# A change to a kernel

A Trainium2 kernel in raw Bass. Each change is traced through the code before it is run; then its result is given, and at the end why.

## The inputs

From the reference program:

~~~python
kernel_name = 'mk_adj_preln_d1_adj_r2_6c73da'
_drawn_inputs = setup_inputs
def setup_inputs(seed: int=0):
    np.random.seed(seed)
    _w = jnp.asarray
    def _rec_inputs():
        import jax
        import jax.numpy as jnp
        _gk = jax.random.key(seed)
        x = -0.0005207 + 1.001 * jax.random.normal(jax.random.fold_in(_gk, 1), (16, 512, 128), jnp.float32)
        _a = jax.random.bernoulli(jax.random.fold_in(_gk, 2), 0.03125, (16, 512, 512))
        _a = jnp.logical_or(_a, jnp.swapaxes(_a, -1, -2))
        _a = jnp.logical_or(_a, jnp.eye(512, dtype=bool))
        _af = _a.astype(jnp.float32)
        _af = _af * jax.random.uniform(jax.random.fold_in(_gk, 3), (16, 512, 512), jnp.float32, 0.05, 1)
        adj = _af
        return (x, adj)
    x, adj = _rec_inputs()
    def _L0_gnn_setup():
        import jax, jax.numpy as jnp
        import numpy as np
        B, N, F = (8, 512, 128)
        OUT, REL = (128, 16)
        NADJ = 7
        key = jax.random.key(seed)
        k0, k1, k2, k3, k4 = jax.random.split(key, 5)
        features = jax.random.normal(k0, (B, N, F), dtype=jnp.float32)
        A1 = jax.random.uniform(k1, (B, N, N), dtype=jnp.float32)
        A2 = jax.random.uniform(k2, (B, N, N), dtype=jnp.float32)
        W = jax.random.normal(k3, (NADJ, F + REL, OUT), dtype=jnp.float32) * 0.05
        W_edges = jnp.ones((NADJ, REL), dtype=jnp.float32)
        b = jax.random.uniform(k4, (N, OUT), dtype=jnp.float32, minval=-0.05, maxval=0.05)
        return {'features': features, 'A1': A1, 'A2': A2, 'W': W, 'W_edges': W_edges, 'b': b}
    _L0_gnn_all = _L0_gnn_setup()
    _L0_gnn_in = {k: v for k, v in _L0_gnn_all.items() if k in ('W', 'W_edges', 'b')}
    del _L0_gnn_all
    return {'x': x, 'adj': adj, 'L0_gnn_W': _L0_gnn_in['W'], 'L0_gnn_W_edges': _L0_gnn_in['W_edges'], 'L0_gnn_b': _L0_gnn_in['b']}
def setup_inputs(seed=0):
    import zlib
    import numpy as np
    out = dict(_drawn_inputs(seed))
    spreads = {'L0_gnn_W_edges': (1.0, 0.2)}
    factors = {'L0_gnn_b': 8.0}
    for name, (base, spread) in spreads.items():
        noise = np.random.default_rng([zlib.crc32(name.encode()), seed]).standard_normal(out[name].shape)
        drawn = base * np.exp(spread * noise) if base else spread * noise
        out[name] = jnp.asarray(drawn.astype(out[name].dtype))
    for name, factor in factors.items():
        out[name] = (out[name] * factor).astype(out[name].dtype)
    return out
~~~

## The kernel

This version passes the check below. Parts that the changes do not touch are left out, as marked.

~~~python
from contextlib import ExitStack
import concourse.bass as bass
from concourse import mybir
def gnn_layer(nc, x, adj, W, W_edges, bias, out):
    fp32 = mybir.dt.float32
    fp32r = mybir.dt.float32r
    ALU = mybir.AluOpType
    ACT = mybir.ActivationFunctionType
    B, N, F = x.shape
    R, FE, O = W.shape
    REL = FE - F
    P = 128
    C = N // P
    EPS = 1e-5
    WARM = 8
    FWD, BWD, EYE = (0, 1), (3, 4), (2, 5, 6)
    ORDER = (*EYE, *FWD, *BWD)
    PLACE = {r: i for i, r in enumerate(ORDER)}
    W_EYE = len(EYE)
    BANK = {EYE[0]: 0, EYE[1]: 1, FWD[0]: 2, FWD[1]: 0, BWD[0]: 2, BWD[1]: 0, EYE[2]: 1}
    S = 2 * C
    Q = 32
    G = P // Q
    PAIRS = B // 2
    HALF = N // 2
    ctx = ExitStack()
    with ctx:
        def sb(name, shape, dt=fp32):
            return ctx.enter_context(nc.sbuf_tensor(name, shape, dt))
        def bank(name):
            return ctx.enter_context(nc.psum_tensor(name, [P, N], fp32))
        def sem(name):
            return ctx.enter_context(nc.semaphore(name))
        def pair(make, name, *args):
            return [make(f"{name}{q}", *args) for q in range(2)]
# ... lines 36 to 38 left out
        w_hi = sb("w_hi", [P, R, O], fp32r)
        w_lo = sb("w_lo", [P, R, O], fp32r)
# ... lines 41 to 60 left out
        ht_hi = pair(sb, "ht_hi", [P, N], fp32r)
        ht_lo = pair(sb, "ht_lo", [P, N], fp32r)
# ... lines 63 to 73 left out
        bwd_hi = sb("bwd_hi", [P, N], fp32r)
        bwd_lo = sb("bwd_lo", [P, N], fp32r)
# ... lines 76 to 78 left out
        at_ps = pair(bank, "at_ps")
        turn_ps = bank("turn_ps")
        fwd_ps = bank("fwd_ps")
        bwd_ps = bank("bwd_ps")
        rel_ps = [bank(f"rel_ps{i}") for i in range(3)]
        sums_dram = [nc.dram_tensor(f"sums_dram{q}", [S, P], fp32, kind="Internal").ap() for q in range(2)]
        def is_batch(b, n):
            return isinstance(b, int) and b == n
        def by_pe(b, i):
            return i < C - 1 or is_batch(b, 0) or is_batch(b, 1)
        def at_from(b, i):
            if not by_pe(b, i):
                return at_last
            return rel_ps[i] if isinstance(b, int) and b == 0 and i < 2 else at_ps[i % 2]
# ... lines 93 to 110 left out
        a_lo_ready = [sem(f"a_lo_ready{j}") for j in range(C)]
        a_turned = [sem(f"a_turned{i}") for i in range(C)]
        at_hi_ready = [sem(f"at_hi_ready{i}") for i in range(C)]
        at_lo_ready = [sem(f"at_lo_ready{i}") for i in range(C)]
        sums_turned, sum_rows_ready = sem("sums_turned"), sem("sum_rows_ready")
        xb_ready = sem("xb_ready")
        fwd_done, fwd_hi_ready, fwd_lo_ready = sem("fwd_done"), sem("fwd_hi_ready"), sem("fwd_lo_ready")
        bwd_done, bwd_hi_ready, bwd_lo_ready = sem("bwd_done"), sem("bwd_hi_ready"), sem("bwd_lo_ready")
        filled = {r: sem(f"filled{r}") for r in (*FWD, *BWD)}
        rel_done = [sem(f"rel_done{r}") for r in range(R)]
        joined = [sem(f"joined{r}") for r in range(R)]
        best_turned, out_ready = sem("best_turned"), sem("out_ready")
        half_filled, half_done, half_joined, half_stored = (
            sem(s) for s in ("half_filled", "half_done", "half_joined", "half_stored"))
        half_turned, half_out_ready = pair(sem, "half_turned"), pair(sem, "half_out_ready")
        def wait(eng, semaphore, count):
            if not isinstance(count, int) or count > 0:
                eng.wait_ge(semaphore, count)
        def after(k, q):
            return (k, 1) if q == 0 else (k + 1, 0)
        def before(k, q):
            return (k, 0) if q == 1 else (k - 1, 1)
        def rel_bank(b, r):
            return rel_ps[2] if isinstance(b, int) and b == 0 and r == EYE[1] else rel_ps[BANK[r]]
        def later_batches(eng, step):
            step(0, 1, 2)
            with eng.Fori(1, PAIRS - 1) as k:
                step(k, 0, 2)
                step(k, 1, 2)
            step(PAIRS - 1, 0, 1)
            step(PAIRS - 1, 1, 0)
        def by_blocks(nodes):
            return nodes.rearrange("(c n) (g f) -> g n c f", n=Q, f=Q)
        def store_half(queue, half, blocks):
            cols = slice(half * HALF, (half + 1) * HALF)
            queue.wait_ge(half_out_ready[half], 1)
            for g in blocks:
                queue.dma_start(by_blocks(out[B - 1, cols, :])[g],
                                o_sb[1][g * Q:(g + 1) * Q, cols].rearrange("n (c f) -> n c f", f=Q)
                                ).then_inc(half_stored, 16)
        block = ctx.enter_context(nc.Block())
        @block.sync
        def _(sp):
            def load_x(k, q):
                sp.dma_start(x_sb[q][:], x[2 * k + q, :, :].rearrange("(j p) f -> p j f", p=P)).then_inc(x_loaded[q], 16)
            def load_by_blocks(to, nodes, loaded):
                for g in range(G):
                    sp.dma_start(to[g * Q:(g + 1) * Q, :].rearrange("n (c f) -> n c f", f=Q),
                                 by_blocks(nodes)[g]).then_inc(loaded, 16)
            def store_by_blocks(nodes, held, stored):
                for g in range(G):
                    sp.dma_start(by_blocks(nodes)[g],
                                 held[g * Q:(g + 1) * Q, :].rearrange("n (c f) -> n c f", f=Q)).then_inc(stored, 16)
            def load_a(k, q, j):
                sp.dma_start(a_sb[q][:, j, :], adj[2 * k + q, j * P:(j + 1) * P, :]).then_inc(a_loaded[q][j], 16)
            def reload_x(k, q):
                sp.wait_ge(h_ready, 2 * k + q + 1)
                load_x(k + 1, q)
            def load_xp(k, q):
                wait(sp, xb_ready, 2 * k + q - 1)
                load_by_blocks(xp_sb[q], x[2 * k + q, :, :], xp_loaded[q])
            def reload_a(k, q):
                b = 2 * k + q
                sp.wait_ge(a_turned[C - 2], b + 1)
                if is_batch(b, 0) or is_batch(b, 1):
                    sp.wait_ge(first_turned, b + 1)
                for first in range(0, C, 2):
                    sp.wait_ge(a_lo_ready[first], b + 1)
                    sp.wait_ge(a_lo_ready[first + 1], b + 1)
                    sp.dma_start(a_sb[q][:, first:first + 2, :],
                                 adj[2 * k + 2 + q, first * P:(first + 2) * P, :].rearrange("(j p) m -> p j m", p=P)
                                 ).then_inc(a_loaded[q][first + 1], 16)
            def load_a_blocks(k, q):
                b = 2 * k + q
                wait(sp, a_turned[C - 1], b - 3)
                load_by_blocks(a_blocks[q], adj[b, :, (C - 1) * P:], a_blocks_loaded[q])
            def store_sums(k, q):
                sp.wait_ge(sum_rows_ready, 2 * k + q + 1)
                sp.dma_start(sums_dram[q][:, :], sum_rows[q][:]).then_inc(sums_stored[q], 16)
            def spread_sums(k, q):
                sp.wait_ge(sums_stored[q], 16 * (k + 1))
                sp.dma_start(sum_all[q][:].rearrange("p t n -> p (t n)"),
                             sums_dram[q].rearrange("s p -> (s p)").unsqueeze(0).to_broadcast([P, 2 * N])
                             ).then_inc(sums_spread[q], 16)
            def store(k, q):
                sp.wait_ge(out_ready, 2 * k + q + 1)
                store_by_blocks(out[2 * k + q, :, :], o_sb[q], out_stored[q])
            def load_w(relations, loaded):
                n = len(relations)
                first, place = relations[0], PLACE[relations[0]]
                sp.dma_start(w_sb[:, place:place + n, :],
                             W[first:first + n, 0:F, :].rearrange("r f o -> f r o")).then_inc(loaded, 16)
            def first_steps():
                load_x(0, 0)
                load_a(0, 0, 1)
                load_a(0, 0, 3)
                sp.wait_ge(a_loaded[0][0], 16)
                load_x(0, 1)
                load_w(EYE[:1], w_loaded)
                load_w(EYE[1:], w_loaded)
                for j in range(C):
                    load_a(0, 1, j)
                load_w(FWD, w_rest_loaded)
                load_w(BWD, w_rest_loaded)
                reload_x(0, 0)
                reload_a(0, 0)
                store_sums(0, 0)
                load_a_blocks(1, 0)
                spread_sums(0, 0)
                reload_x(0, 1)
                load_by_blocks(bias_sb, bias, bias_loaded)
                load_xp(0, 0)
                load_a_blocks(1, 1)
                load_xp(0, 1)
                store_sums(0, 1)
                reload_a(0, 1)
                spread_sums(0, 1)
            def step(k, q, more):
                if more:
                    reload_x(k, q)
                    load_xp(k, q)
                    load_a_blocks(k + 1, q)
                store_sums(k, q)
                if more:
                    reload_a(k, q)
                spread_sums(k, q)
                store(k - 1, q)
                if not more:
                    load_xp(k, q)
            first_steps()
            with sp.Fori(1, PAIRS - 1) as k:
                step(k, 0, True)
                step(k, 1, True)
            step(PAIRS - 1, 0, False)
            step(PAIRS - 1, 1, False)
            store(PAIRS - 1, 0)
            for half in range(2):
                store_half(sp, half, range(0, G // 2))
            sp.wait_ge(out_stored[0], G * 16 * PAIRS)
            sp.wait_ge(out_stored[1], G * 16 * (PAIRS - 1))
            sp.wait_ge(half_stored, 2 * G * 16)
        @block.gpsimd
        def _(pool):
            def reciprocal_std(k, q):
                b = 2 * k + q
                pool.wait_ge(mean_var_ready, b + 1)
                wait(pool, h_ready, b - 1)
                pool.tensor_tensor(var_eps[q][:], mean_var[q][:, :, 1], eps[:], ALU.add)
                pool.tensor_tensor(neg_mean[q][:], mean_var[q][:, :, 0], minus_one[:], ALU.mult).then_inc(ve_ready, 1)
                pool.wait_ge(ve_ready, b + 1)
                pool.tensor_tensor(rstd[q][:], var_eps[q][:], minus_half[:], ALU.pow).then_inc(rstd_ready, 1)
                pool.wait_ge(rstd_ready, b + 1)
                pool.tensor_tensor(shift[q][:], neg_mean[q][:], rstd[q][:], ALU.mult).then_inc(shift_ready, 1)
            def split_a(k, q, j):
                b = 2 * k + q
                pool.wait_ge(a_hi_ready[j], b + 1)
                wait(pool, bwd_done, b - 1)
                pool.tensor_tensor(a_lo[q][:, j, :], a_sb[q][:, j, :], a_hi[q][:, j, :].bitcast(fp32),
                                   ALU.subtract).then_inc(a_lo_ready[j], 1)
            def split_h(k, q):
                b = 2 * k + q
                pool.wait_ge(h_hi_ready, b + 1)
                wait(pool, fwd_done, b - 1)
                wait(pool, bwd_done, b - 1)
                pool.tensor_tensor(h_lo[q][:], h_sb[q][:], h_hi[q][:].bitcast(fp32),
                                   ALU.subtract).then_inc(h_lo_ready, 1)
            def add_bias(k, q):
                b = 2 * k + q
                pool.wait_ge(xp_loaded[q], G * 16 * (k + 1))
                wait(pool, out_ready, b - 1)
                pool.tensor_tensor(xb_sb[q][:], xp_sb[q][:], bias_sb[:], ALU.add).then_inc(xb_ready, 1)
            def finish(k, q):
                b = 2 * k + q
                pool.wait_ge(best_turned, b + 1)
                pool.wait_ge(xb_ready, b + 1)
                wait(pool, out_stored[q], G * 16 * k)
                pool.tensor_tensor(o_sb[q][:], turned[q][:], xb_sb[q][:], ALU.add).then_inc(out_ready, 1)
            def split_w(n, places):
                pool.wait_ge(w_hi_ready, n + 1)
                pool.tensor_tensor(w_lo[:, places, :], w_sb[:, places, :], w_hi[:, places, :].bitcast(fp32),
                                   ALU.subtract).then_inc(w_lo_ready, 1)
            def first_step():
                ahead = (0, 1)
                split_a(0, 0, 2)
                split_a(0, 0, 3)
                reciprocal_std(*ahead)
                split_w(0, slice(0, W_EYE))
                split_h(*ahead)
            def step(k, q, left):
                if is_batch(2 * k + q, 1):
                    split_w(1, slice(W_EYE, R))
                    reciprocal_std(*after(k, q))
                    split_a(k, q, 0)
                    split_a(k, q, 1)
                    split_a(k, q, 2)
                    split_a(k, q, 3)
                    pool.wait_ge(bias_loaded, G * 16)
                else:
                    if left:
                        reciprocal_std(*after(k, q))
                    split_a(k, q, 2)
                    split_a(k, q, 3)
                    finish(k - 1, q)
                add_bias(*before(k, q))
                if left:
                    ahead = after(k, q)
                    split_h(*ahead)
                    split_a(*ahead, 0)
                    split_a(*ahead, 1)
            pool.memset(ident[:], 0.0).then_inc(ident_zeroed, 1)
            pool.memset(minus_half[:], -0.5)
            pool.memset(eps[:], EPS)
            pool.memset(minus_one[:], -1.0).then_inc(consts_ready, 1)
            pool.wait_ge(ident_zeroed, 1)
            pool.affine_select(out=ident[:], in_=ident[:], compare_op=ALU.not_equal, fill=1.0, base=0,
                               pattern=[[-1, P]], channel_multiplier=1).then_inc(ident_ready, 1)
            pool.wait_ge(consts_ready, 1)
            pool.wait_ge(ve_ready, 1)
            pool.tensor_tensor(rstd[0][:], var_eps[0][:], minus_half[:], ALU.pow).then_inc(rstd_ready, 1)
            first_step()
            later_batches(pool, step)
            add_bias(PAIRS - 1, 1)
            finish(PAIRS - 1, 0)
            pool.wait_ge(half_turned[0], 1)
            pool.wait_ge(xb_ready, B)
            pool.wait_ge(out_stored[1], G * 16 * (PAIRS - 1))
            pool.tensor_tensor(o_sb[1][:, 0:HALF], turned[1][:, 0:HALF], xb_sb[1][:, 0:HALF],
                               ALU.add).then_inc(half_out_ready[0], 1)
        @block.scalar
        def _(act):
            def round_a(k, q, j):
                b = 2 * k + q
                act.wait_ge(a_loaded[q][j if isinstance(k, int) and k == 0 else j // 2 * 2 + 1], 16 * (k + 1))
                wait(act, bwd_done, b - 1)
                wait(act, sums_turned, b - 1)
                act.activation(a_hi[q][:, j, :], a_sb[q][:, j, :], ACT.Copy,
                               accum_out=sums[q][:, 0, j:j + 1]).then_inc(a_hi_ready[j], 1)
            def round_at(k, q, i):
                b = 2 * k + q
                if i < C - 1:
                    act.wait_ge(a_turned[i], b + 1)
                elif by_pe(b, i):
                    act.wait_ge(first_turned, b + 1)
                else:
                    act.wait_ge(a_turned[i], b - 1)
                wait(act, fwd_done, b - 1)
                wait(act, sums_turned, b - 1)
                act.activation(at_hi[q][:, i, :], at_from(b, i)[:], ACT.Copy,
                               accum_out=sums[q][:, 1, i:i + 1]).then_inc(at_hi_ready[i], 1)
            def normalise(k, q):
                b = 2 * k + q
                act.wait_ge(x_loaded[q], 16 * (k + 1))
                act.wait_ge(shift_ready, b + 1)
                wait(act, h_lo_ready, b - 1)
                wait(act, h_turned, b - 1)
                for j in range(C):
                    last = act.activation(h_sb[q][:, j, :], x_sb[q][:, j, :], ACT.Relu,
                                          bias=shift[q][:, j:j + 1], scale=rstd[q][:, j:j + 1])
                last.then_inc(h_ready, 1)
            def round_ht(k, q):
                b = 2 * k + q
                act.wait_ge(h_turned, b + 1)
                wait(act, rel_done[EYE[-1]], b - 1)
                act.activation(ht_hi[q][:], turn_ps[:], ACT.Copy).then_inc(ht_hi_ready, 1)
            def round_fwd(k, q):
                b = 2 * k + q
                act.wait_ge(fwd_done, b + 1)
                wait(act, rel_done[FWD[-1]], b)
                act.activation(fwd_hi[:], fwd_ps[:], ACT.Copy).then_inc(fwd_hi_ready, 1)
            def round_bwd(k, q):
                b = 2 * k + q
                act.wait_ge(bwd_done, b + 1)
                wait(act, rel_done[BWD[-1]], b)
                act.activation(bwd_hi[:], bwd_ps[:], ACT.Copy).then_inc(bwd_hi_ready, 1)
            def take_sums(k, q, turned_ps=turn_ps):
                act.wait_ge(sums_turned, 2 * k + q + 1)
                wait(act, sums_stored[q], 16 * k)
                act.activation(sum_rows[q][:], turned_ps[0:S, 0:P], ACT.Copy).then_inc(sum_rows_ready, 1)
            def fill(k, q, r, to, after_it, cols=slice(0, N)):
                act.wait_ge(sums_spread[q], 16 * (k + 1))
                act.activation(to[:, cols], sum_all[q][:, 0 if r in FWD else 1, cols], ACT.Copy,
                               scale=c_col[:, r:r + 1]).then_inc(after_it, 1)
            def join_first(k, q):
                b = 2 * k + q
                r = ORDER[0]
                act.wait_ge(rel_done[r], b + 1)
                wait(act, best_turned, b - 1)
                act.activation(best[q][:], rel_bank(b, r)[:], ACT.Identity,
                               bias=c_col[:, r:r + 1]).then_inc(joined[r], 1)
            def round_w(places):
                act.activation(w_hi[:, places, :], w_sb[:, places, :], ACT.Copy).then_inc(w_hi_ready, 1)
            def first_step():
                ahead = (0, 1)
                act.wait_ge(w_loaded, 2 * 16)
                round_w(slice(0, W_EYE))
                take_sums(0, 0, rel_ps[1])
                round_at(*ahead, 0)
                round_at(*ahead, 1)
                normalise(*ahead)
                round_fwd(0, 0)
                act.wait_ge(c_ready, 1)
                join_first(0, 0)
                round_at(*ahead, 2)
                round_ht(*ahead)
                act.wait_ge(w_rest_loaded, 2 * 16)
                round_w(slice(W_EYE, R))
                round_at(*ahead, 3)
                round_a(*ahead, 0)
                round_a(*ahead, 1)
            def step(k, q, left):
                b = 2 * k + q
                prev = before(k, q)
                second = is_batch(b, 1)
                if not second:
                    round_at(k, q, 2)
                    round_at(k, q, 3)
                join_first(k, q)
                if not second:
                    take_sums(k, q)
                if second:
                    act.wait_ge(joined[EYE[1]], b)
                else:
                    act.wait_ge(joined[BWD[0]], b - 1)
                fill(*prev, FWD[0], rel_ps[BANK[FWD[0]]], filled[FWD[0]])
                act.wait_ge(joined[EYE[0]], b + 1)
                fill(*prev, FWD[1], rel_ps[BANK[FWD[1]]], filled[FWD[1]])
                if left:
                    ahead = after(k, q)
                    normalise(*ahead)
                if second:
                    round_bwd(*prev)
                    round_a(k, q, 2)
                    round_a(k, q, 3)
                act.wait_ge(joined[FWD[0]], b)
                fill(*prev, BWD[0], rel_ps[BANK[BWD[0]]], filled[BWD[0]])
                if left:
                    round_at(*ahead, 0)
                    if second:
                        take_sums(k, q, rel_ps[1])
                else:
                    round_fwd(k, q)
                act.wait_ge(joined[FWD[1]], b)
                fill(*prev, BWD[1], rel_ps[BANK[BWD[1]]], filled[BWD[1]])
                if left:
                    round_at(*ahead, 1)
                    round_ht(*ahead)
                    round_fwd(k, q)
                    for j in range(C):
                        round_a(*ahead, j)
                    round_bwd(k, q)
# ... lines 461 to 467 left out
            def normalise_chunk(j):
                act.activation(h_sb[0][:, j, :], x_sb[0][:, j, :], ACT.Relu, bias=shift[0][:, j:j + 1],
                               scale=rstd[0][:, j:j + 1]).then_inc(h_ready if j == C - 1 else h0_ready, 1)
            round_a(0, 0, 0)
            round_a(0, 0, 1)
            act.wait_ge(x_loaded[0], 16)
            act.wait_ge(shift_ready, 1)
            for j in range(C):
                normalise_chunk(j)
            round_a(0, 0, 2)
            round_a(0, 0, 3)
            for i in range(C):
                round_at(0, 0, i)
            round_ht(0, 0)
            first_step()
            later_batches(act, step)
            k, q = PAIRS - 1, 1
            act.wait_ge(joined[BWD[0]], B - 1)
            fill(k, q, FWD[0], rel_ps[BANK[FWD[0]]], filled[FWD[0]])
            act.wait_ge(joined[BWD[1]], B - 1)
            fill(k, q, FWD[1], rel_ps[BANK[FWD[1]]], filled[FWD[1]])
            act.wait_ge(fwd_lo_ready, B)
            fill(k, q, BWD[0], fwd_ps, filled[BWD[0]])
            round_bwd(k, q)
            act.wait_ge(joined[EYE[2]], B)
            fill(k, q, BWD[1], rel_ps[BANK[EYE[2]]], half_filled, slice(0, HALF))
            act.wait_ge(bwd_lo_ready, B)
            fill(k, q, BWD[1], bwd_ps, filled[BWD[1]], slice(HALF, N))
            for half in range(2):
                store_half(act, half, range(G // 2, G))
        @block.vector
        def _(dve):
            def moments(k, q):
                dve.wait_ge(x_loaded[q], 16 * (k + 1))
                for j in range(C):
                    last = dve.bn_stats(stats[q][:, j, :], x_sb[q][:, j, :])
                last.then_inc(bn_done, 1)
            def mean_and_variance(q):
                for j in range(C):
                    last = dve.bn_aggr(mean_var[q][:, j, :], stats[q][:, j, :])
                last.then_inc(mean_var_ready, 1)
            def turn_a_blocks(k, q):
                b = 2 * k + q
                dve.wait_ge(a_blocks_loaded[q], G * 16 * k)
                if not is_batch(b, 2):
                    dve.wait_ge(at_lo_ready[C - 1], b)
                dve.transpose(at_last[:], a_blocks[q][:]).then_inc(a_turned[C - 1], 1)
            def round_h(k, q):
                b = 2 * k + q
                dve.wait_ge(h_ready, b + 1)
                wait(dve, fwd_done, b - 1)
                wait(dve, bwd_done, b - 1)
                dve.tensor_copy(h_hi[q][:], h_sb[q][:]).then_inc(h_hi_ready, 1)
            def split_at(k, q, i):
                b = 2 * k + q
                dve.wait_ge(at_hi_ready[i], b + 1)
                wait(dve, fwd_done, b - 1)
                dve.tensor_tensor(at_lo[q][:, i, :], at_from(b, i)[:], at_hi[q][:, i, :].bitcast(fp32),
                                  ALU.subtract).then_inc(at_lo_ready[i], 1)
            def split_ht(k, q):
                b = 2 * k + q
                dve.wait_ge(ht_hi_ready, b + 1)
                wait(dve, rel_done[EYE[-1]], b - 1)
                dve.tensor_tensor(ht_lo[q][:], turn_ps[:], ht_hi[q][:].bitcast(fp32),
                                  ALU.subtract).then_inc(ht_lo_ready, 1)
            def split_fwd(k, q):
                dve.wait_ge(fwd_hi_ready, 2 * k + q + 1)
                dve.tensor_tensor(fwd_lo[:], fwd_ps[:], fwd_hi[:].bitcast(fp32),
                                  ALU.subtract).then_inc(fwd_lo_ready, 1)
            def split_bwd(k, q):
                dve.wait_ge(bwd_hi_ready, 2 * k + q + 1)
                dve.tensor_tensor(bwd_lo[:], bwd_ps[:], bwd_hi[:].bitcast(fp32),
                                  ALU.subtract).then_inc(bwd_lo_ready, 1)
            def join(k, q, r, held=None):
                b = 2 * k + q
                held = rel_bank(b, r) if held is None else held
                dve.wait_ge(rel_done[r], b + 1)
                dve.wait_ge(joined[ORDER[ORDER.index(r) - 1]], b + 1)
                if r in EYE:
                    dve.scalar_tensor_tensor(out=best[q][:], in0=held[:], scalar=c_col[:, r:r + 1],
                                             in1=best[q][:], op0=ALU.add, op1=ALU.max).then_inc(joined[r], 1)
                else:
                    dve.tensor_tensor(best[q][:], held[:], best[q][:], ALU.max).then_inc(joined[r], 1)
            def turn_best(k, q):
                b = 2 * k + q
                dve.wait_ge(joined[ORDER[-1]], b + 1)
                wait(dve, out_ready, b - 1)
                dve.transpose(turned[q][:], best[q][:]).then_inc(best_turned, 1)
            def first_step():
                ahead = (0, 1)
                dve.wait_ge(own_relation_ready, 1)
                dve.wait_ge(wedge_loaded, 16)
                dve.tensor_tensor(wedge_cols[:], wedge[:].to_broadcast([R * REL, R]), own_relation[:],
                                  ALU.mult).then_inc(wedge_cols_ready, 1)
                split_at(*ahead, 0)
                split_at(*ahead, 1)
                dve.wait_ge(c_multiplied, 1)
                dve.tensor_copy(c_col[:], turn_ps[:, 0:R]).then_inc(c_ready, 1)
                moments(1, 0)
                round_h(*ahead)
                split_fwd(0, 0)
                dve.wait_ge(bn_done, 3)
                mean_and_variance(0)
                split_at(*ahead, 2)
                split_ht(*ahead)
                join(0, 0, EYE[1])
                join(0, 0, EYE[2])
                split_at(*ahead, 3)
            def step(k, q, left):
                b = 2 * k + q
                prev = before(k, q)
                if not is_batch(b, 1):
                    split_at(k, q, 2)
                    split_at(k, q, 3)
                split_bwd(*prev)
                join(k, q, EYE[1])
                if left:
                    ahead = after(k, q)
                    turn_a_blocks(*ahead)
                join(*prev, FWD[0])
                if left:
                    round_h(*ahead)
                join(*prev, FWD[1])
                if left:
                    split_at(*ahead, 0)
                else:
                    split_fwd(k, q)
                if left > 1:
                    moments(k + 1, q)
                join(*prev, BWD[0])
                if left > 1:
                    dve.wait_ge(bn_done, b + 3)
                if left:
                    split_at(*ahead, 1)
                if left > 1:
                    mean_and_variance(q)
                if left:
                    split_fwd(k, q)
                join(*prev, BWD[1])
                if left:
                    split_ht(*ahead)
                else:
                    turn_best(*prev)
                join(k, q, EYE[2])
                if left:
                    turn_best(*prev)
            dve.memset(warm[:].bitcast(fp32), 0.0).then_inc(warm_zeroed, 1)
            dve.wait_ge(ident_ready, 1)
            dve.tensor_reduce(own_relation[:], ident[0:R * REL, 0:R * REL].rearrange("p (r d) -> p r d", d=REL),
                              mybir.AxisListType.X, ALU.add).then_inc(own_relation_ready, 1)
            moments(0, 0)
            dve.wait_ge(bn_done, 1)
            mean_and_variance(0)
            dve.wait_ge(mean_var_ready, 1)
            dve.wait_ge(consts_ready, 1)
            dve.tensor_tensor(var_eps[0][:], mean_var[0][:, :, 1], eps[:], ALU.add).then_inc(ve_ready, 1)
            def split_a(j):
                dve.wait_ge(a_hi_ready[j], 1)
                dve.tensor_tensor(a_lo[0][:, j, :], a_sb[0][:, j, :], a_hi[0][:, j, :].bitcast(fp32),
                                  ALU.subtract).then_inc(a_lo_ready[j], 1)
            def round_h_chunk(j):
                last = j == C - 1
                dve.wait_ge(h_ready if last else h0_ready, 1 if last else j + 1)
                dve.tensor_copy(h_hi[0][:, j, :], h_sb[0][:, j, :]).then_inc(h_hi_ready if last else h0_hi_ready, 1)
            def split_h_chunk(j):
                last = j == C - 1
                dve.wait_ge(h_hi_ready if last else h0_hi_ready, 1 if last else j + 1)
                dve.tensor_tensor(h_lo[0][:, j, :], h_sb[0][:, j, :], h_hi[0][:, j, :].bitcast(fp32),
                                  ALU.subtract).then_inc(h_lo_ready if last else h0_lo_ready, 1)
            split_a(0)
            dve.wait_ge(rstd_ready, 1)
# ... lines 639 to 641 left out
            for j in range(C):
                round_h_chunk(j)
                split_h_chunk(j)
            moments(0, 1)
            dve.wait_ge(bn_done, 2)
            mean_and_variance(1)
            for i in range(C):
                split_at(0, 0, i)
            split_ht(0, 0)
            first_step()
            later_batches(dve, step)
            k, q = PAIRS - 1, 1
            split_bwd(k, q)
            join(k, q, FWD[0])
            join(k, q, FWD[1])
            join(k, q, BWD[0], fwd_ps)
            dve.wait_ge(joined[BWD[0]], B)
            dve.wait_ge(out_ready, B - 2)
            for half, (held, done, count) in enumerate(((rel_ps[BANK[EYE[2]]], half_done, 1),
                                                        (bwd_ps, rel_done[BWD[1]], B))):
                cols = slice(half * HALF, (half + 1) * HALF)
                dve.wait_ge(done, count)
                dve.tensor_tensor(best[q][:, cols], held[:, cols], best[q][:, cols], ALU.max).then_inc(half_joined, 1)
                dve.wait_ge(half_joined, half + 1)
                dve.transpose(turned[q][:, cols], best[q][:, cols]).then_inc(half_turned[half], 1)
            cols = slice(HALF, N)
            dve.wait_ge(half_turned[1], 1)
            dve.wait_ge(xb_ready, B)
            dve.wait_ge(out_stored[1], G * 16 * (PAIRS - 1))
            dve.tensor_tensor(o_sb[q][:, cols], turned[q][:, cols], xb_sb[q][:, cols], ALU.add).then_inc(half_out_ready[1], 1)
        @block.tensor
        def _(pe):
            def turn_a(k, q, i):
                b = 2 * k + q
                if i == 0:
                    for j in range(C) if isinstance(k, int) and k == 0 else (1, 3):
                        pe.wait_ge(a_loaded[q][j], 16 * (k + 1))
                if i >= 2:
                    pe.wait_ge(at_lo_ready[i - 2], b + 1)
                elif i == 0:
                    pe.wait_ge(at_lo_ready[2], b)
                else:
                    pe.wait_ge(at_lo_ready[C - 1 if is_batch(b, 1) or is_batch(b, 2) else 1], b)
                for j in range(C):
                    last = pe.transpose(at_from(b, i)[:, j * P:(j + 1) * P], a_sb[q][:, j, i * P:(i + 1) * P], ident[:])
                last.then_inc(first_turned if i == C - 1 else a_turned[i], 1)
            def turn_h(k, q):
                b = 2 * k + q
                pe.wait_ge(h_ready, b + 1)
                wait(pe, ht_lo_ready, b)
                if not any(is_batch(b, n) for n in range(3)):
                    pe.wait_ge(sum_rows_ready, b)
                for j in range(C):
                    last = pe.transpose(turn_ps[:, j * P:(j + 1) * P], h_sb[q][:, j, :], ident[:])
                last.then_inc(h_turned, 1)
            def turn_sums(k, q, to=turn_ps):
                b = 2 * k + q
                pe.wait_ge(a_hi_ready[C - 1], b + 1)
                pe.wait_ge(at_hi_ready[C - 1], b + 1)
                if is_batch(b, 0):
                    pe.wait_ge(at_lo_ready[1], 1)
                else:
                    pe.wait_ge(ht_lo_ready, b + 1)
                pe.transpose(to[0:S, 0:P], sums[q][:].rearrange("p t c -> p (t c)"), ident[:]).then_inc(sums_turned, 1)
            def passes(out, w_hi_, w_lo_, m_hi, m_lo, start, stop, onto=False):
                pe.matmul(out, w_hi_, m_hi, start=start, stop=False, skip_group_check=onto)
                pe.matmul(out, w_hi_, m_lo, start=False, stop=False, skip_group_check=onto)
                return pe.matmul(out, w_lo_, m_hi, start=False, stop=stop, skip_group_check=onto)
            def bwd(k, q, j):
                b = 2 * k + q
                if isinstance(b, int) and b == 0 and j < C - 1:
                    pe.wait_ge(h0_hi_ready, j + 1)
                    pe.wait_ge(h0_lo_ready, j + 1)
                elif j == 0 or (isinstance(b, int) and b == 0):
                    pe.wait_ge(h_hi_ready, b + 1)
                    pe.wait_ge(h_lo_ready, b + 1)
                if j == 0:
                    wait(pe, bwd_lo_ready, b)
                pe.wait_ge(a_hi_ready[j], b + 1)
                pe.wait_ge(a_lo_ready[j], b + 1)
                last = passes(bwd_ps[:], h_hi[q][:, j, :], h_lo[q][:, j, :], a_hi[q][:, j, :], a_lo[q][:, j, :],
                              j == 0, j == C - 1)
                if j == C - 1:
                    last.then_inc(bwd_done, 1)
            def fwd(k, q, i):
                b = 2 * k + q
                if i == 0:
                    pe.wait_ge(h_hi_ready, b + 1)
                    pe.wait_ge(h_lo_ready, b + 1)
                    wait(pe, fwd_lo_ready, b)
                pe.wait_ge(at_hi_ready[i], b + 1)
                pe.wait_ge(at_lo_ready[i], b + 1)
                last = passes(fwd_ps[:], h_hi[q][:, i, :], h_lo[q][:, i, :], at_hi[q][:, i, :], at_lo[q][:, i, :],
                              i == 0, i == C - 1)
                if i == C - 1:
                    last.then_inc(fwd_done, 1)
            def eye(k, q, r):
                b = 2 * k + q
                if r == EYE[0]:
                    pe.wait_ge(ht_hi_ready, b + 1)
                    pe.wait_ge(ht_lo_ready, b + 1)
                    if is_batch(b, 1):
                        pe.wait_ge(joined[EYE[0]], 1)
                    else:
                        wait(pe, joined[BWD[1]], b - 1)
                elif r == EYE[1]:
                    wait(pe, joined[EYE[2]], b)
                else:
                    if is_batch(b, 0) or is_batch(b, 1):
                        pe.wait_ge(sum_rows_ready, b + 1)
                    if not is_batch(b, 0):
                        pe.wait_ge(joined[EYE[1]], b + 1)
                passes(rel_bank(b, r)[:], w_hi[:, PLACE[r], :], w_lo[:, PLACE[r], :], ht_hi[q][:], ht_lo[q][:],
                       True, True).then_inc(rel_done[r], 1)
            def along(k, q, r, to=None):
                b = 2 * k + q
                to = rel_ps[BANK[r]] if to is None else to
                pe.wait_ge(filled[r], b + 1)
                if is_batch(b, 0):
                    pe.wait_ge(w_hi_ready, 2)
                    pe.wait_ge(w_lo_ready, 2)
                if r in FWD:
                    hi, lo = fwd_hi, fwd_lo
                    pe.wait_ge(fwd_hi_ready, b + 1)
                    pe.wait_ge(fwd_lo_ready, b + 1)
                else:
                    hi, lo = bwd_hi, bwd_lo
                    pe.wait_ge(bwd_hi_ready, b + 1)
                    pe.wait_ge(bwd_lo_ready, b + 1)
                passes(to[:], w_hi[:, PLACE[r], :], w_lo[:, PLACE[r], :], hi[:], lo[:], False, True, onto=True).then_inc(rel_done[r], 1)
            def first_step():
                ahead = (0, 1)
                bwd(0, 0, 0)
                bwd(0, 0, 1)
                turn_h(0, 0)
                bwd(0, 0, 2)
                fwd(0, 0, 0)
                bwd(0, 0, 3)
                turn_sums(0, 0, rel_ps[1])
                turn_a(*ahead, 0)
                turn_a(*ahead, 1)
                fwd(0, 0, 1)
                fwd(0, 0, 2)
                pe.wait_ge(we_loaded, 16)
                pe.wait_ge(wedge_cols_ready, 1)
                pe.wait_ge(ht_lo_ready, 1)
                pe.matmul(turn_ps[:, 0:R], we_sb[:], wedge_cols[:], start=True, stop=True).then_inc(c_multiplied, 1)
                fwd(0, 0, 3)
                pe.wait_ge(w_hi_ready, 1)
                pe.wait_ge(w_lo_ready, 1)
                eye(0, 0, EYE[0])
                turn_a(*ahead, 2)
                pe.wait_ge(c_ready, 1)
                turn_h(*ahead)
                turn_a(*ahead, 3)
                eye(0, 0, EYE[1])
                eye(0, 0, EYE[2])
            def step(k, q, left):
                b = 2 * k + q
                ahead, prev = after(k, q), before(k, q)
                fwd(k, q, 0)
                eye(k, q, EYE[0])
                fwd(k, q, 1)
                if not is_batch(b, 1):
                    turn_sums(k, q)
                eye(k, q, EYE[1])
                fwd(k, q, 2)
                along(*prev, FWD[0])
                fwd(k, q, 3)
                along(*prev, FWD[1])
                if left:
                    turn_a(*ahead, 0)
                    turn_a(*ahead, 1)
                    turn_h(*ahead)
                if is_batch(b, 1):
                    pe.wait_ge(joined[EYE[1]], b + 1)
                    turn_sums(k, q, rel_ps[1])
                bwd(k, q, 0)
                along(*prev, BWD[0])
                bwd(k, q, 1)
                along(*prev, BWD[1])
                bwd(k, q, 2)
                eye(k, q, EYE[2])
                bwd(k, q, 3)
                if left:
                    turn_a(*ahead, 2)
            pe.wait_ge(warm_zeroed, 1)
            for _ in range(WARM):
                pe.matmul(rel_ps[2][:], warm[:, 0:P], warm[:], start=True, stop=True)
            pe.wait_ge(ident_ready, 1)
            for j in range(C):
                pe.wait_ge(a_loaded[0][j], 16)
                for i in range(C):
                    last = pe.transpose(at_from(0, i)[:, j * P:(j + 1) * P], a_sb[0][:, j, i * P:(i + 1) * P], ident[:])
                    if j == C - 1:
                        last.then_inc(first_turned if i == C - 1 else a_turned[i], 1)
            first_step()
            later_batches(pe, step)
            k, q = PAIRS - 1, 1
            along(k, q, FWD[0])
            along(k, q, FWD[1])
            along(k, q, BWD[0], fwd_ps)
            r = BWD[1]
            for half, (to, ready, count, done) in enumerate(((rel_ps[BANK[EYE[2]]], half_filled, 1, half_done),
                                                             (bwd_ps, filled[r], B, rel_done[r]))):
                cols = slice(half * HALF, (half + 1) * HALF)
                pe.wait_ge(ready, count)
                passes(to[:, cols], w_hi[:, PLACE[r], :], w_lo[:, PLACE[r], :], bwd_hi[:, cols], bwd_lo[:, cols],
                       False, True, onto=True).then_inc(done, 1)
_INS = ["x", "adj", "L0_gnn_W", "L0_gnn_W_edges", "L0_gnn_b"]
def kernel(**inputs):
    import numpy as np
    import concourse.bacc as bacc
    from concourse import mybir
    from concourse.bass_utils import run_bass_kernel_spmd
    nc = bacc.Bacc("TRN2", target_bir_lowering=False, num_devices=1)
    arrays, args = {}, []
    for name in _INS:
        a = np.ascontiguousarray(inputs[name])
        arrays[f"in_{name}"] = a
        args.append(nc.dram_tensor(f"in_{name}", a.shape, mybir.dt.from_np(a.dtype), kind="ExternalInput").ap())
    out = nc.dram_tensor("out", inputs["x"].shape, mybir.dt.float32, kind="ExternalOutput").ap()
    gnn_layer(nc, *args, out)
    r = run_bass_kernel_spmd(nc, [arrays], core_ids=[0])
    return r.results[0]["out"]
~~~

## The check

Each version is built for the chip and then run in the instruction-level simulator with its race detector on. The run must end, and the outputs must be finite and agree with the reference within bounds. A version can fail by a data race, a semaphore race, a deadlock, NaN or inf, wrong values, a read of memory that it has not written, or a refusal by the build. The simulator fills memory that was never written with NaN and refuses most reads of bytes that still belong to an earlier tile. The race detector takes semaphore waits and drains, with what follows from them, as order. Queue order serves between TensorE's matmuls and transposes, except in the row-tile case below; on another engine it does not order a compute instruction's write after an earlier compute instruction's read, whatever the distance. It also counts as data races, when nothing orders them, two engines on one PSUM bank and 32-partition quadrant, reads included; two matmuls from different row tiles of one tiling mode into one bank and quadrant; and two Pool instructions in which different Q7 cores both read or both write the same 16 partitions, the cores being counted from each operand's start partition. A wait on an engine's compute instruction covers its earlier compute instructions. Most reads of SBUF or PSUM bytes last written under another tensor's name are refused, padding included.

## Change 1, to the kernel above

~~~diff
--- before.py
+++ after.py
@@ -120,8 +120,9 @@
         rel_done = [sem(f"rel_done{r}") for r in range(R)]
         joined = [sem(f"joined{r}") for r in range(R)]
         best_turned, out_ready = sem("best_turned"), sem("out_ready")
-        half_filled, half_done, half_joined, half_stored = (
-            sem(s) for s in ("half_filled", "half_done", "half_joined", "half_stored"))
+        half_hi_ready, half_lo_ready = pair(sem, "half_hi_ready"), pair(sem, "half_lo_ready")
+        half_filled, half_done = pair(sem, "half_filled"), pair(sem, "half_done")
+        half_joined, half_stored = sem("half_joined"), sem("half_stored")
         half_turned, half_out_ready = pair(sem, "half_turned"), pair(sem, "half_out_ready")
         def wait(eng, semaphore, count):
             if not isinstance(count, int) or count > 0:
@@ -141,6 +142,8 @@
             step(PAIRS - 1, 1, 0)
         def by_blocks(nodes):
             return nodes.rearrange("(c n) (g f) -> g n c f", n=Q, f=Q)
+        def half_bank(half):
+            return rel_ps[BANK[EYE[1]]] if half == 0 else at_ps[0]
         def store_half(queue, half, blocks):
             cols = slice(half * HALF, (half + 1) * HALF)
             queue.wait_ge(half_out_ready[half], 1)
@@ -228,15 +231,14 @@
             def step(k, q, more):
                 if more:
                     reload_x(k, q)
-                    load_xp(k, q)
+                load_xp(k, q)
+                if more:
                     load_a_blocks(k + 1, q)
                 store_sums(k, q)
                 if more:
                     reload_a(k, q)
                 spread_sums(k, q)
                 store(k - 1, q)
-                if not more:
-                    load_xp(k, q)
             first_steps()
             with sp.Fori(1, PAIRS - 1) as k:
                 step(k, 0, True)
@@ -329,8 +331,8 @@
             pool.tensor_tensor(rstd[0][:], var_eps[0][:], minus_half[:], ALU.pow).then_inc(rstd_ready, 1)
             first_step()
             later_batches(pool, step)
+            finish(PAIRS - 1, 0)
             add_bias(PAIRS - 1, 1)
-            finish(PAIRS - 1, 0)
             pool.wait_ge(half_turned[0], 1)
             pool.wait_ge(xb_ready, B)
             pool.wait_ge(out_stored[1], G * 16 * (PAIRS - 1))
@@ -482,17 +484,21 @@
             first_step()
             later_batches(act, step)
             k, q = PAIRS - 1, 1
+            act.wait_ge(fwd_lo_ready, B)
+            fill(k, q, BWD[0], fwd_ps, filled[BWD[0]])
+            act.wait_ge(joined[EYE[1]], B)
+            fill(k, q, BWD[1], half_bank(0), half_filled[0], slice(0, HALF))
             act.wait_ge(joined[BWD[0]], B - 1)
             fill(k, q, FWD[0], rel_ps[BANK[FWD[0]]], filled[FWD[0]])
+            act.wait_ge(at_lo_ready[2], B)
+            fill(k, q, BWD[1], half_bank(1), half_filled[1], slice(HALF, N))
             act.wait_ge(joined[BWD[1]], B - 1)
             fill(k, q, FWD[1], rel_ps[BANK[FWD[1]]], filled[FWD[1]])
-            act.wait_ge(fwd_lo_ready, B)
-            fill(k, q, BWD[0], fwd_ps, filled[BWD[0]])
-            round_bwd(k, q)
-            act.wait_ge(joined[EYE[2]], B)
-            fill(k, q, BWD[1], rel_ps[BANK[EYE[2]]], half_filled, slice(0, HALF))
-            act.wait_ge(bwd_lo_ready, B)
-            fill(k, q, BWD[1], bwd_ps, filled[BWD[1]], slice(HALF, N))
+            act.wait_ge(bwd_done, B)
+            act.wait_ge(rel_done[BWD[1]], B - 1)
+            for half in range(2):
+                cols = slice(half * HALF, (half + 1) * HALF)
+                act.activation(bwd_hi[:, cols], bwd_ps[:, cols], ACT.Copy).then_inc(half_hi_ready[half], 1)
             for half in range(2):
                 store_half(act, half, range(G // 2, G))
         @block.vector
@@ -592,6 +598,7 @@
                     split_at(*ahead, 0)
                 else:
                     split_fwd(k, q)
+                    join(k, q, EYE[2], at_ps[1])
                 if left > 1:
                     moments(k + 1, q)
                 join(*prev, BWD[0])
@@ -606,11 +613,8 @@
                 join(*prev, BWD[1])
                 if left:
                     split_ht(*ahead)
-                else:
-                    turn_best(*prev)
-                join(k, q, EYE[2])
-                if left:
-                    turn_best(*prev)
+                    join(k, q, EYE[2])
+                turn_best(*prev)
             dve.memset(warm[:].bitcast(fp32), 0.0).then_inc(warm_zeroed, 1)
             dve.wait_ge(ident_ready, 1)
             dve.tensor_reduce(own_relation[:], ident[0:R * REL, 0:R * REL].rearrange("p (r d) -> p r d", d=REL),
@@ -651,16 +655,19 @@
             first_step()
             later_batches(dve, step)
             k, q = PAIRS - 1, 1
-            split_bwd(k, q)
             join(k, q, FWD[0])
+            for half in range(2):
+                cols = slice(half * HALF, (half + 1) * HALF)
+                dve.wait_ge(half_hi_ready[half], 1)
+                dve.tensor_tensor(bwd_lo[:, cols], bwd_ps[:, cols], bwd_hi[:, cols].bitcast(fp32),
+                                  ALU.subtract).then_inc(half_lo_ready[half], 1)
             join(k, q, FWD[1])
             join(k, q, BWD[0], fwd_ps)
             dve.wait_ge(joined[BWD[0]], B)
             dve.wait_ge(out_ready, B - 2)
-            for half, (held, done, count) in enumerate(((rel_ps[BANK[EYE[2]]], half_done, 1),
-                                                        (bwd_ps, rel_done[BWD[1]], B))):
-                cols = slice(half * HALF, (half + 1) * HALF)
-                dve.wait_ge(done, count)
+            for half in range(2):
+                held, cols = half_bank(half), slice(half * HALF, (half + 1) * HALF)
+                dve.wait_ge(half_done[half], 1)
                 dve.tensor_tensor(best[q][:, cols], held[:, cols], best[q][:, cols], ALU.max).then_inc(half_joined, 1)
                 dve.wait_ge(half_joined, half + 1)
                 dve.transpose(turned[q][:, cols], best[q][:, cols]).then_inc(half_turned[half], 1)
@@ -735,9 +742,12 @@
                               i == 0, i == C - 1)
                 if i == C - 1:
                     last.then_inc(fwd_done, 1)
-            def eye(k, q, r):
-                b = 2 * k + q
-                if r == EYE[0]:
+            def eye(k, q, r, to=None):
+                b = 2 * k + q
+                to = rel_bank(b, r) if to is None else to
+                if is_batch(b, B - 1) and r == EYE[-1]:
+                    pe.wait_ge(at_lo_ready[1], B)
+                elif r == EYE[0]:
                     pe.wait_ge(ht_hi_ready, b + 1)
                     pe.wait_ge(ht_lo_ready, b + 1)
                     if is_batch(b, 1):
@@ -751,7 +761,7 @@
                         pe.wait_ge(sum_rows_ready, b + 1)
                     if not is_batch(b, 0):
                         pe.wait_ge(joined[EYE[1]], b + 1)
-                passes(rel_bank(b, r)[:], w_hi[:, PLACE[r], :], w_lo[:, PLACE[r], :], ht_hi[q][:], ht_lo[q][:],
+                passes(to[:], w_hi[:, PLACE[r], :], w_lo[:, PLACE[r], :], ht_hi[q][:], ht_lo[q][:],
                        True, True).then_inc(rel_done[r], 1)
             def along(k, q, r, to=None):
                 b = 2 * k + q
@@ -809,6 +819,8 @@
                 along(*prev, FWD[0])
                 fwd(k, q, 3)
                 along(*prev, FWD[1])
+                if not left:
+                    eye(k, q, EYE[2], at_ps[1])
                 if left:
                     turn_a(*ahead, 0)
                     turn_a(*ahead, 1)
@@ -821,7 +833,10 @@
                 bwd(k, q, 1)
                 along(*prev, BWD[1])
                 bwd(k, q, 2)
-                eye(k, q, EYE[2])
+                if left:
+                    eye(k, q, EYE[2])
+                else:
+                    along(k, q, FWD[0])
                 bwd(k, q, 3)
                 if left:
                     turn_a(*ahead, 2)
@@ -838,16 +853,22 @@
             first_step()
             later_batches(pe, step)
             k, q = PAIRS - 1, 1
-            along(k, q, FWD[0])
             along(k, q, FWD[1])
-            along(k, q, BWD[0], fwd_ps)
-            r = BWD[1]
-            for half, (to, ready, count, done) in enumerate(((rel_ps[BANK[EYE[2]]], half_filled, 1, half_done),
-                                                             (bwd_ps, filled[r], B, rel_done[r]))):
-                cols = slice(half * HALF, (half + 1) * HALF)
-                pe.wait_ge(ready, count)
-                passes(to[:, cols], w_hi[:, PLACE[r], :], w_lo[:, PLACE[r], :], bwd_hi[:, cols], bwd_lo[:, cols],
-                       False, True, onto=True).then_inc(done, 1)
+            for r in BWD:
+                for half in range(2):
+                    cols = slice(half * HALF, (half + 1) * HALF)
+                    if r == BWD[0]:
+                        pe.wait_ge(filled[r], B)
+                        to, done = fwd_ps, None if half == 0 else rel_done[r]
+                    else:
+                        pe.wait_ge(half_filled[half], 1)
+                        to, done = half_bank(half), half_done[half]
+                    pe.wait_ge(half_hi_ready[half], 1)
+                    pe.wait_ge(half_lo_ready[half], 1)
+                    last = passes(to[:, cols], w_hi[:, PLACE[r], :], w_lo[:, PLACE[r], :], bwd_hi[:, cols],
+                                  bwd_lo[:, cols], False, True, onto=True)
+                    if done is not None:
+                        last.then_inc(done, 1)
 _INS = ["x", "adj", "L0_gnn_W", "L0_gnn_W_edges", "L0_gnn_b"]
 def kernel(**inputs):
     import numpy as np
~~~

### Trace

1. Hunks in order.
   - Semaphores: `half_hi_ready`, `half_lo_ready`, `half_filled` and `half_done` become pairs. `half_joined` and `half_stored` stay single.
   - `half_bank`: half 0 is `rel_ps[1]`, half 1 is `at_ps[0]`.
   - SP: `load_xp` moves ahead of `store_sums` in the last two steps.
   - Pool: `finish(7,0)` now precedes `add_bias(7,1)`.
   - ACT tail: fills are reordered, and `round_bwd` is replaced by two half copies of `bwd_ps`.
   - DVE: batch 15's `EYE[2]` join reads `at_ps[1]` earlier, and `bwd_lo` is made in halves.
   - PE: `eye` takes `to`. Batch 15's `EYE[2]` goes to `at_ps[1]`, `along(15, FWD[0])` sits before `bwd 3`, and the BWD tail runs by halves.

2. Constants: B=16, PAIRS=8, C=4, G=4, HALF=256. The last step has b=15, q=1, left=0.

3. Can SP stall in the moved `load_xp`? For b=14 it needs `xb_ready` 13, given by `add_bias(12)` in Pool step 13. For b=15 it needs 14, given by `add_bias(13)` in Pool step 14. Pool step 14 also needs `finish(12)` with `out_stored[0]` >= 384, and batch 10 is stored in SP step 12. Neither depends on SP step 15. For the WAR on `xp_sb[q]`, `xb_ready` >= b-1 covers the read by `add_bias(b-2)`. A middle trip, b=6, waits for 5 exactly as before. No stall.

4. Pool tail. `finish(14)` needs `best_turned` 15 (DVE step 15), `xb_ready` 15 (`add_bias(14)` in Pool step 15) and `out_stored[0]` 448 (batch 12, SP step 14). `add_bias(15)` then needs `xp_loaded[1]` 512 and `out_ready` 14, and the latter covers the read of `xb_sb[1]` by `finish(13)`. All are reachable. Operands start at the same partitions, so the Q7 cores keep their own rows.

5. `EYE[2]` of batch 15 in `at_ps[1]`. PE waits `at_lo_ready[1]` >= 16. That is `split_at(15,1)`, which itself waited on `at_hi_ready[1]` 16, so both readers are finished. The skipped `ht_hi_ready`/`ht_lo_ready` waits were made by `eye(…, EYE[0])` earlier on PE. The matmul has start True, so it does not use older contents. Inside `Fori`, `is_batch` is False and nothing changes. The DVE join waits `rel_done[6]` 16 and `joined[5]` 16. PE reaches that eye after `along(14, FWD[1])`, whose fills come from ACT before any later wait. Closed.

6. Does `along(15, FWD[0])` before `bwd 3` form a cycle? It needs `filled[0]` 16, which is ACT's third tail fill. ACT first needs `fwd_lo_ready` 16 (DVE step 15), `sums_spread[1]` 128 (SP step 15), `joined[5]` 16 and `joined[3]` 15. The last follows `along(14, BWD[0])`, earlier on PE. None needs `bwd_done` 16. ACT's half copies wait for `bwd_done` only after all fills. No cycle.

7. Tail banks. `fwd_ps` is filled after `fwd_lo_ready` 16. `rel_ps[1]` is filled after `joined[5]` 16, and its former `EYE[2]` use is gone. `rel_ps[2]` is filled after `joined[3]` 15, `rel_ps[0]` after `joined[4]` 15, and `at_ps[0]` after `at_lo_ready[2]` 16. PE waits on the matching fill each time. The fills are ordered.

8. `bwd_ps` by halves. ACT, after `bwd_done` 16 and `rel_done[4]` 15, runs `act.activation(bwd_hi[:, cols], bwd_ps[:, cols], ACT.Copy).then_inc(half_hi_ready[half], 1)` for columns 0:256 and then at once for 256:512. DVE does `dve.wait_ge(half_hi_ready[half], 1)` and, for half 0, reads `bwd_ps[:, 0:256]`.
   - Is ACT's second read ordered against DVE's first? DVE's half 0 waits for `half_hi_ready[0]` only, which fires at the end of ACT's first copy.
   - ACT's second copy waits for nothing from DVE. The preceding `join(15, FWD[0])` waits `rel_done[0]` and `joined[6]`, and neither comes from ACT's second copy.
   - So ACT reads columns 256:512 and DVE reads 0:256 of one bank, on all four quadrants, with no order either way. The Trainium skill's PSUM page says ScalarE and VectorE in one bank × quadrant collide even when both only read and the columns are disjoint. The check counts this as a race. The replaced code had one whole-bank copy and DVE waited for it.

9. Remaining place: written bits in `at_ps[0]`. `passes` for BWD[1], half 1, uses start False over columns 256:512 on top of the fill. The bank's last PE writers are the four transposes of `turn_a(15, 2)`, columns j*128. That bank is reused for transposes every batch with overwriting results. By the skill's PSUM page an fp32 transpose sets bits on its outputs, so each transpose must itself start a group.
   - A start clears the bits of the whole 2 KiB bank on the quadrants it writes. After j=3 only columns 384:512 have bits set, and 256:384 are clear.
   - The first pass then overwrites the filled term in 256:384. Batch 15 loses its `c_col` × sum term there before the max. These are finite wrong values, met later than step 8. Half 0 in `rel_ps[1]` is sound, as `eye(15, EYE[1])` wrote all 512 columns.

10. Rest of the tail. For each half, PE waits `half_hi_ready` and `half_lo_ready` before reading `bwd_hi`/`bwd_lo`. WAR on `bwd_lo` is closed too: DVE waits `half_hi_ready`, and ACT incremented it after waiting `rel_done[4]` 15. `rel_done[3]` rises once, on half 1, to 16, and `join(15, BWD[0], fwd_ps)` waits for that.

11. Weighing: the unordered ACT and DVE reads of `bwd_ps` are in the code on every schedule and come before the final BWD[1] matmuls. The lost fill in `at_ps[0]` would show only in the compared outputs. The forecast is a data race through a PSUM bank conflict, with wrong values behind it.

Verdict before the run: it fails with a data race (chance of passing: 4 in 100).

### Result

The version failed with a data race.

~~~text
PsumBankConflict: PSUM bank conflict (core 0): DVE READ(bwd_ps) and the earlier Activation READ(bwd_ps) both use PSUM bank 4, partitions 0-31, and nothing orders them: the earlier instruction is Activation instruction #345 and engine DVE is only synchronized with Activation instructions through #344.
Prior Instruction I-990 : ACT Activation out=[dt.float32r@bwd_hi_set+256:[[512, 128], [1, 256]]] in=[dt.float32@bwd_ps_set+256:[[512, 128], [1, 256]], 0, 1, 0] func=ActivationFunctionType.Copy  update:S[half_hi_ready1]++1
Current Instruction I-1378 : DVE TensorTensor wait:S[half_hi_ready0]>=1 out=[dt.float32r@bwd_lo_set:[[512, 128], [1, 256]]] in=[dt.float32@bwd_ps_set:[[512, 128], [1, 256]], dt.float32@bwd_hi_set:[[512, 128], [1, 256]]] op=AluOpType.subtract  update:S[half_lo_ready0]++1
~~~

## Trying a fix

Step 8 found it: Activation #345 (I-990, columns 256:512) is unordered against DVE's I-1378 on bank 4, synchronized only through #344. DVE must wait for `half_hi_ready[1]`. Step 9's bits need a fully written bank: `at_ps[1]`, after `joined[EYE[2]]` reaches 16.

~~~diff
--- before.py
+++ after.py
@@ -144,5 +144,5 @@
             return nodes.rearrange("(c n) (g f) -> g n c f", n=Q, f=Q)
         def half_bank(half):
-            return rel_ps[BANK[EYE[1]]] if half == 0 else at_ps[0]
+            return rel_ps[BANK[EYE[1]]] if half == 0 else at_ps[1]
         def store_half(queue, half, blocks):
             cols = slice(half * HALF, (half + 1) * HALF)
@@ -491,5 +491,5 @@
             act.wait_ge(joined[BWD[0]], B - 1)
             fill(k, q, FWD[0], rel_ps[BANK[FWD[0]]], filled[FWD[0]])
-            act.wait_ge(at_lo_ready[2], B)
+            act.wait_ge(joined[EYE[2]], B)
             fill(k, q, BWD[1], half_bank(1), half_filled[1], slice(HALF, N))
             act.wait_ge(joined[BWD[1]], B - 1)
@@ -659,5 +659,5 @@
             for half in range(2):
                 cols = slice(half * HALF, (half + 1) * HALF)
-                dve.wait_ge(half_hi_ready[half], 1)
+                dve.wait_ge(half_hi_ready[1], 1)
                 dve.tensor_tensor(bwd_lo[:, cols], bwd_ps[:, cols], bwd_hi[:, cols].bitcast(fp32),
                                   ALU.subtract).then_inc(half_lo_ready[half], 1)
~~~

Both ACT copies end before DVE reads `bwd_ps`. `eye(15, EYE[2])` writes all 512 columns of `at_ps[1]`, so the fill is added to. The new wait cannot close a cycle: DVE makes that join before `join(14, BWD[0])`, which ACT has already awaited for the preceding fill. It also orders the fill after both engines' earlier reads. The remaining risk is a hidden fault elsewhere in the reordered tail; none was found there. Chance of passing: 90 in 100.

The patched version passed the check.

The run confirms that the order now holds and that the patched version ends with right values; it was not run on a chip. The patch cures the fault, giving up only the overlap of ACT's second copy with DVE's first subtraction. The PE passes by halves stay. ACT could instead wait for `half_lo_ready[0]` before its second copy. The move to `at_ps[1]` was not tested alone, so step 9's loss stays unproven.

## Why change 1 failed

The deciding rule stands in the check's text: two engines on one PSUM bank and quadrant need an order, reads included. Before the change, `split_bwd(k, q)` waited for the one whole-bank copy of `round_bwd(k, q)`, and ACT's next access to `bwd_ps` stood behind `act.wait_ge(bwd_lo_ready, B)`.

A chip would be harmed wherever the two reads overlap in time, which is likely here because ACT goes straight on (not run).

The trace in hindsight. The forecast of the trace was right, and step 8 decided it.

Step 1 is false in a detail: "`half_hi_ready`, `half_lo_ready` ... become pairs". These two are new names; `half_filled` and `half_done` existed before, as single semaphores.

Step 5 is false in a detail: "The skipped `ht_hi_ready`/`ht_lo_ready` waits". `eye` made these waits for `EYE[0]` only, before the change too. What batch 15's `EYE[2]` now skips is `pe.wait_ge(joined[EYE[1]], b + 1)`, which guarded `rel_ps[1]`, a bank that this call no longer writes.

Step 9 rests on an inference about the flags of `pe.transpose`, whose body is not printed. Its lost fill in `at_ps[0]` is likely but was not seen, since the race stopped the version. The patched version does not meet it: its `half_bank(1)` is `at_ps[1]`, where `eye(15, EYE[2])` wrote all 512 columns with one start.

The failing result settled the bank conflict only. The passing run also bears out the stall and cycle arguments of steps 3, 4 and 6, for the patched version, which ran to its end.

To carry over. When one whole-bank PSUM copy is split into pieces with a semaphore each, check that the producer's next piece is ordered against the other engine's read of the previous piece, because disjoint columns of one bank and quadrant still conflict, even for two reads.
